# Two alternating accumulators for the expert down-projection, with the TensorE wait relaxed by one slot

A Trainium2 kernel in raw Bass, reviewed for correctness before it was run.

## The reference

~~~python
import numpy as np
import jax
import jax.numpy as jnp
def _softmax(x, axis=-1):
    return jax.nn.softmax(x, axis=axis)
def _gelu(x):
    return jax.nn.gelu(x, approximate=True)
def _silu(x):
    return jax.nn.silu(x)
def _sigmoid(x):
    return jax.nn.sigmoid(x)
def _layernorm(x, axis=-1, eps=1e-05):
    m = jnp.mean(x, axis=axis, keepdims=True)
    v = jnp.var(x, axis=axis, keepdims=True)
    return (x - m) / jnp.sqrt(v + eps)
def _scatter_add(tgt, idx, src, axis=0):
    return tgt.at[idx].add(src)
def _segment_sum(src, seg, n):
    return jax.ops.segment_sum(src, seg, n)
kernel_name = 'mk_adj_ffn_d1_adj_r2_e0c368'
def setup_inputs(seed: int=0):
    np.random.seed(seed)
    _w = jnp.asarray
    def _rec_inputs():
        import jax
        import jax.numpy as jnp
        _gk = jax.random.key(seed)
        x = -0.0003929 + 0.9999 * jax.random.normal(jax.random.fold_in(_gk, 1), (128, 64, 128), jnp.float32)
        _w = (1.0 + jnp.arange(64, dtype=jnp.float32)) ** (-0.5)
        _w = _w / _w.mean()
        _pij = jnp.clip(0.0625 * _w[:, None] * _w[None, :], 0.0, 1.0)
        _a = jax.random.uniform(jax.random.fold_in(_gk, 2), (64, 64)) < _pij
        _a = jnp.logical_or(_a, jnp.swapaxes(_a, -1, -2))
        _a = jnp.logical_or(_a, jnp.eye(64, dtype=bool))
        _af = _a.astype(jnp.float32)
        _af = _af * jax.random.uniform(jax.random.fold_in(_gk, 3), (64, 64), jnp.float32, 0.05, 1)
        adj = _af
        return (x, adj)
    x, adj = _rec_inputs()
    def _L0_gnn_setup():
        import jax, jax.numpy as jnp
        import numpy as np
        EPS = 1e-05
        def _batchnorm(x, gamma, beta):
            mu = jnp.mean(x, axis=0)
            var = jnp.var(x, axis=0)
            return (x - mu) * jax.lax.rsqrt(var + EPS) * gamma + beta
        key = jax.random.key(seed)
        ks = jax.random.split(key, 4)
        b, n, d, h, o = (32, 1024, 128, 256, 128)
        features = jax.random.normal(ks[0], (b, n, d), dtype=jnp.float32)
        A = jax.random.uniform(ks[1], (n, n), dtype=jnp.float32)
        lim1 = float(np.sqrt(6.0 / (d + h)))
        W1 = jax.random.uniform(ks[2], (h, d), minval=-lim1, maxval=lim1, dtype=jnp.float32)
        b1 = jnp.zeros((h,), jnp.float32)
        lim2 = float(np.sqrt(6.0 / (h + o)))
        W2 = jax.random.uniform(ks[3], (o, h), minval=-lim2, maxval=lim2, dtype=jnp.float32)
        b2 = jnp.zeros((o,), jnp.float32)
        g1 = jnp.ones((h,), jnp.float32)
        be1 = jnp.zeros((h,), jnp.float32)
        g2 = jnp.ones((o,), jnp.float32)
        be2 = jnp.zeros((o,), jnp.float32)
        return {'features': features, 'A': A, 'W1': W1, 'b1': b1, 'g1': g1, 'be1': be1, 'W2': W2, 'b2': b2, 'g2': g2, 'be2': be2}
    _L0_gnn_all = _L0_gnn_setup()
    _L0_gnn_in = {k: v for k, v in _L0_gnn_all.items() if k in ('W1', 'b1', 'g1', 'be1', 'W2', 'b2', 'g2', 'be2')}
    del _L0_gnn_all
    def _L0_ffn_setup():
        import jax, jax.numpy as jnp
        import numpy as np
        N_EXPERTS = 8
        TOP_K = 2
        key = jax.random.key(seed)
        ks = jax.random.split(key, 5)
        B, T, C, E, H = (8, 1024, 128, 8, 341)
        scale = 1.0 / np.sqrt(C)
        return {'x': jax.random.normal(ks[0], (B, T, C), dtype=jnp.float32), 'router_w': jax.random.normal(ks[1], (E, C), dtype=jnp.float32) * scale, 'w1': jax.random.normal(ks[2], (E, H, C), dtype=jnp.float32) * scale, 'w2': jax.random.normal(ks[3], (E, C, H), dtype=jnp.float32) * (1.0 / np.sqrt(H)), 'w3': jax.random.normal(ks[4], (E, H, C), dtype=jnp.float32) * scale}
    _L0_ffn_all = _L0_ffn_setup()
    _L0_ffn_in = {k: v for k, v in _L0_ffn_all.items() if k in ('router_w', 'w1', 'w2', 'w3')}
    del _L0_ffn_all
    return {'x': x, 'adj': adj, 'L0_gnn_W1': _L0_gnn_in['W1'], 'L0_gnn_b1': _L0_gnn_in['b1'], 'L0_gnn_g1': _L0_gnn_in['g1'], 'L0_gnn_be1': _L0_gnn_in['be1'], 'L0_gnn_W2': _L0_gnn_in['W2'], 'L0_gnn_b2': _L0_gnn_in['b2'], 'L0_gnn_g2': _L0_gnn_in['g2'], 'L0_gnn_be2': _L0_gnn_in['be2'], 'L0_ffn_router_w': _L0_ffn_in['router_w'], 'L0_ffn_w1': _L0_ffn_in['w1'], 'L0_ffn_w2': _L0_ffn_in['w2'], 'L0_ffn_w3': _L0_ffn_in['w3']}
def reference(x, adj, L0_gnn_W1, L0_gnn_b1, L0_gnn_g1, L0_gnn_be1, L0_gnn_W2, L0_gnn_b2, L0_gnn_g2, L0_gnn_be2, L0_ffn_router_w, L0_ffn_w1, L0_ffn_w2, L0_ffn_w3):
    import jax
    import jax.numpy as jnp
    def _L0_gnn_ref(features, A, W1, b1, g1, be1, W2, b2, g2, be2):
        import jax, jax.numpy as jnp
        import numpy as np
        EPS = 1e-05
        def _batchnorm(x, gamma, beta):
            mu = jnp.mean(x, axis=0)
            var = jnp.var(x, axis=0)
            return (x - mu) * jax.lax.rsqrt(var + EPS) * gamma + beta
        b, n, d = features.shape
        A_norm = A + jnp.eye(n, dtype=A.dtype)
        deg = jnp.sum(A_norm, axis=0) + jnp.sum(A_norm, axis=1) - jnp.diagonal(A_norm)
        dinv = jax.lax.rsqrt(deg)
        A_hat = A_norm * dinv[:, None] * dinv[None, :]
        agg = jnp.einsum('nm,bmd->bnd', A_hat, features)
        x = agg.reshape(-1, d)
        h = jax.nn.relu(_batchnorm(x @ W1.T + b1, g1, be1))
        out = h @ W2.T + b2
        out = _batchnorm(out, g2, be2)
        return out.reshape(b, n, -1)
    def _L0_ffn_ref(x, router_w, w1, w2, w3):
        import jax, jax.numpy as jnp
        import numpy as np
        N_EXPERTS = 8
        TOP_K = 2
        B, T, C = x.shape
        flat = x.reshape(-1, C)
        logits = flat @ router_w.T
        probs = jax.nn.softmax(logits, axis=-1)
        topk_probs, topk_idx = jax.lax.top_k(probs, TOP_K)
        topk_probs = topk_probs / (jnp.sum(topk_probs, axis=-1, keepdims=True) + 1e-09)
        onehot = jax.nn.one_hot(topk_idx, N_EXPERTS, dtype=flat.dtype)
        gates = jnp.einsum('nk,nke->ne', topk_probs, onehot)
        h1 = jnp.einsum('nc,ehc->neh', flat, w1)
        h3 = jnp.einsum('nc,ehc->neh', flat, w3)
        h = jax.nn.silu(h1) * h3
        y = jnp.einsum('neh,ech->nec', h, w2)
        out = jnp.einsum('ne,nec->nc', gates, y)
        return out.reshape(B, T, C)
    x = x + _L0_gnn_ref(_layernorm(x, axis=-1), adj, L0_gnn_W1, L0_gnn_b1, L0_gnn_g1, L0_gnn_be1, L0_gnn_W2, L0_gnn_b2, L0_gnn_g2, L0_gnn_be2)
    x = x + _L0_ffn_ref(_layernorm(x, axis=-1), L0_ffn_router_w, L0_ffn_w1, L0_ffn_w2, L0_ffn_w3)
    return x
_drawn_inputs = setup_inputs
def setup_inputs(seed=0):
    import zlib
    import numpy as np
    out = dict(_drawn_inputs(seed))
    spreads = {'L0_gnn_b1': (0.0, 0.1),
     'L0_gnn_g1': (1.0, 0.2),
     'L0_gnn_be1': (0.0, 0.1),
     'L0_gnn_b2': (0.0, 0.1),
     'L0_gnn_g2': (1.0, 0.2),
     'L0_gnn_be2': (0.0, 0.1)}
    factors = {}
    for name, (base, spread) in spreads.items():
        noise = np.random.default_rng([zlib.crc32(name.encode()), seed]).standard_normal(out[name].shape)
        drawn = base * np.exp(spread * noise) if base else spread * noise
        out[name] = jnp.asarray(drawn.astype(out[name].dtype))
    for name, factor in factors.items():
        out[name] = (out[name] * factor).astype(out[name].dtype)
    return out
~~~

## The kernel before

This version passed the check below.

Parts that the change does not touch are left out, as marked.

~~~python
import concourse.bass as bass
from concourse import mybir
from contextlib import ExitStack
P = 128
B, N, C = 128, 64, 128
TOK = B * N
T = TOK // P
GT = 4
GR = T // GT
GC = GT * P
QT = T // 4
HID = 256
HALVES = HID // P
E, TOPK, HF = 8, 2, 341
EPS = 1e-5
CHUNKS = (20, 32, 12)
RING = 8
UNIT = 2
UNITS = RING // UNIT
SLOTS = tuple(-(-(TOPK * nt + E - 1) // RING) * RING for nt in CHUNKS)
NS = sum(SLOTS)
ROW = C + 1
HA = 342
HB = 2 * HF - HA
PAD = 512 - HA
KC = 114
KJ = (KC, KC, HF - 2 * KC)
def build(nc, x, adj, gw1, gw2, gvec, rw, w13, w2, out):
    f32, f32r, i32 = mybir.dt.float32, mybir.dt.float32r, mybir.dt.int32
    ACT, ALU, AX = mybir.ActivationFunctionType, mybir.AluOpType, mybir.AxisListType.X
    ds = bass.ds
    V, S = nc.vector, nc.scalar
    chunk0 = [sum(CHUNKS[:c]) for c in range(len(CHUNKS))]
    slot0 = [sum(SLOTS[:c]) for c in range(len(CHUNKS))]
    NTX, NSX = max(CHUNKS), max(SLOTS)
    sent = [nc.dram_tensor(f"sent{c}", [s * P, ROW], f32, kind="Internal").ap() for c, s in enumerate(SLOTS)]
    back = [nc.dram_tensor(f"back{c}", [s * P, C], f32, kind="Internal").ap() for c, s in enumerate(SLOTS)]
    with ExitStack() as ctx:
        def sb(name, shape, dt=f32):
            return ctx.enter_context(nc.sbuf_tensor(name, shape, dt))
        def sem(name):
            return ctx.enter_context(nc.semaphore(name))
# ... lines 43 to 45 left out
        gout = hid[0]
        zrow = big[:, TOK:TOK + T * ROW].rearrange("p (t r) -> p t r", r=ROW)
        w13s = sb("w13s", [P, E * 2 * 2 * HF], f32r)
        w2s = sb("w2s", [KC, E * 3 * 2 * C], f32r)
        zTh, zTl = sb("zTh", [P, 2, P], f32r), sb("zTl", [P, 2, P], f32r)
        hTh, hTl = sb("hTh", [KC, 2, 3 * P], f32r), sb("hTl", [KC, 2, 3 * P], f32r)
        arena = sb("arena", [P, 2 * QT * C + 2 * GC + 2 * HF + 3 * C])
        at = [0]
        def part(n):
            at[0] += n
            return arena[:, at[0] - n:at[0]]
        fring = part(2 * QT * C).rearrange("p (t c) -> p t c", c=C)
        aggT = part(2 * GC).rearrange("p (b n) -> p b n", b=2)
        st13 = part(2 * HF)
        st2 = part(3 * C)
        at[0] = 0
        zslot = part(RING * ROW).rearrange("p (s r) -> p s r", r=ROW)
        lists_at = at[0]
        sil = part(2 * HF).rearrange("p (b n) -> p b n", b=2)
        hsl = part(2 * 3 * KC).rearrange("p (b n) -> p b n", b=2)
        ysl = part(RING * C).rearrange("p (s c) -> p s c", c=C)
        zTr = part(2 * GC).rearrange("p (b n) -> p b n", b=2)
        at[0] = lists_at
        first = part(E * NTX)
        ran = part(E * NTX + 1)
        tmp = [first, ran[:, 1:]] + [part(E * NTX) for _ in range(5)]
        so_e, slot_cmp = first[0:1, 0:NSX], arena[0:1, at[0] - 5 * E * NTX:at[0]]
        ident, ones = sb("ident", [P, P]), sb("ones", [P, P])
        blk, ahat = sb("blk", [P, P]), sb("ahat", [P, P])
        gw1s, gw2s = sb("gw1s", [P, HID]), sb("gw2s", [P, HALVES, C])
        vec, rws = sb("vec", [P, 9]), sb("rws", [P, E])
        b1, g1, be1 = vec[:, 0:2], vec[:, 2:4], vec[:, 4:6]
        b2, g2, be2 = vec[:, 6:7], vec[:, 7:8], vec[:, 8:9]
        zero = sb("zero", [P, ROW])
        st6 = sb("st6", [P, T, 6])
        hst = sb("hst", [P, HALVES, GR * 6])
        ost = sb("ost", [P, GR * 6])
        mean, rstd, nmr = sb("mean", [P, T]), sb("rstd", [P, T]), sb("nmr", [P, T])
        rv, rs, rt = sb("rv", [P, T]), sb("rs", [P, T]), sb("rt", [P, T])
        mv = sb("mv", [P, HALVES, 2])
        bnsc, bnsh = sb("bnsc", [P, 3]), sb("bnsh", [P, 3])
        deg = sb("deg", [P, 4])
        revi, rev = sb("revi", [P, E], i32), sb("rev", [P, E])
        so = sb("so", [1, NSX])
        gate2 = sb("gate2", [P, T])
        idx = [sb(f"idx{k}", [P, T], i32) for k in range(TOPK)]
        etab = sb("etab", [1, NS], i32)
        soi = etab[:, 0:NSX]
        sm = sb("sm", [P, 6, NTX])
        cnt = sb("cnt", [P, 4, E])
        cnti = sb("cnti", [P, 2, E], i32)
        before = sb("before", [P, P])
        ps = ctx.enter_context(nc.psum_tensor("ps", [P, 8, 512], f32))
        psA = [ps[:, b, :] for b in (0, 1)]
        psH = [ps[:, 2 + 2 * b:4 + 2 * b, :] for b in (0, 1)]
        psT = [ps[:, b, :] for b in (2, 3)]
        psZ = [ps[:, b, :] for b in (4, 5)]
        psL = [ps[:, b, :] for b in (6, 7)]
        psR = ps[:, 0, :]
        flat = ps[:, :, :].rearrange("p b n -> p (b n)")
        ps13 = [flat[:, 1024 * b + PAD:1024 * b + PAD + 2 * HF] for b in (0, 1)]
        psz = ps[:, 4, 0:P]
        psh = [ps[0:KC, 5 + b, 0:3 * P] for b in (0, 1)]
        psy = ps[:, 7, 0:2 * C]
        x_in = [sem(f"x_in{q}") for q in range(4)]
        adj_in, par_in = sem("adj_in"), sem("par_in")
        stage13_in, stage2_in = sem("stage13_in"), sem("stage2_in")
        zeroed = sem("zeroed")
        consts, cleared = sem("consts"), sem("cleared")
        split = sem("split")
        stat_ok = sem("stat_ok")
        dseq = sem("dseq")
        root_in, root_out = sem("root_in"), sem("root_out")
        adj_col, adj_sc, adj_T, adj_ok = sem("adj_col"), sem("adj_sc"), sem("adj_T"), sem("adj_ok")
        nmr_ok, f_act = sem("nmr_ok"), sem("f_act")
        f_ready, agg_mm, agg_ev = sem("f_ready"), sem("agg_mm"), sem("agg_ev")
        hid_mm, hid_ev = sem("hid_mm"), sem("hid_ev")
        bn1_ok, bn2_ok, relu_ok = sem("bn1_ok"), sem("bn2_ok"), sem("relu_ok")
        out_mm, out_ev, ostat = sem("out_mm"), sem("out_ev"), sem("ostat")
        bnout, outT_mm, x2_ok = sem("bnout"), sem("outT_mm"), sem("x2_ok")
        z_ok, zr_mm, zr_ev, logit_mm = sem("z_ok"), sem("zr_mm"), sem("zr_ev"), sem("logit_mm")
        ex_in, ex_out = sem("ex_in"), sem("ex_out")
        v2_ok, sel_ok, rank_mm = sem("v2_ok"), sem("sel_ok"), sem("rank_mm")
        routed, etab_ok = sem("routed"), sem("etab_ok")
        sent_k0, sent_k1 = [sem(f"sent_k0_{h}") for h in range(2)], sem("sent_k1")
        regate = sem("regate")
        slot_in = [sem(f"slot_in{u}") for u in range(UNITS)]
        slot_out = [sem(f"slot_out{u}") for u in range(UNITS)]
        zT_mm, zh_ok, zl_ok = sem("zT_mm"), sem("zh_ok"), sem("zl_ok")
        h13_mm, silu_ok, h_ok = sem("h13_mm"), sem("silu_ok"), sem("h_ok")
        hT_mm, hTh_ok, hTl_ok = sem("hT_mm"), sem("hTh_ok"), sem("hTl_ok")
        y_mm, y_lo, y_ev = sem("y_mm"), sem("y_lo"), sem("y_ev")
        got_k0, got_k1 = [sem(f"got_k0_{h}") for h in range(2)], sem("got_k1")
        stored = sem("stored")
        block = ctx.enter_context(nc.Block())
        @block.sync
        def _(sp):
            xv = x.rearrange("(t p) c -> p t c", p=P)
            def load_x(q):
                sp.dma_start(xs[:, q * QT:(q + 1) * QT, :], xv[:, q * QT:(q + 1) * QT, :]).then_inc(x_in[q], 16)
            sp.dma_start(blk[0:N, 0:N], adj).then_inc(adj_in, 16)
            sp.dma_start(blk[N:P, N:P], adj).then_inc(adj_in, 16)
            load_x(0)
            sp.dma_start(gw1s[:, :], gw1).then_inc(par_in, 16)
            sp.dma_start(vec[:, :], gvec).then_inc(par_in, 16)
            for q in range(1, 4):
                load_x(q)
            sp.dma_start(gw2s[:, :, :], gw2.rearrange("(h p) o -> p h o", p=P)).then_inc(par_in, 16)
            sp.dma_start(rws[:, :], rw).then_inc(par_in, 16)
            with sp.Fori(0, E) as e:
                sp.wait_ge(split, e * 4 + 1)
                sp.dma_start(st13, w13[:, ds(e * (2 * HF), 2 * HF)]).then_inc(stage13_in, 16)
                sp.dma_start(st2[0:KC, :].rearrange("p (j c) -> p j c", j=3)[:, 0:2, :],
                             w2[ds(e * HF, 2 * KC), :].rearrange("(j p) c -> p j c", p=KC)).then_inc(stage2_in, 16)
                sp.dma_start(st2[0:KJ[2], 2 * C:3 * C], w2[ds(e * HF + 2 * KC, KJ[2]), :]).then_inc(stage2_in, 16)
            def step(src, u, src_row, dst, dst_row, done):
                if done is not None:
                    sp.wait_ge(y_ev, done)
                if dst is not None:
                    sp.dma_start(dst[ds(dst_row, UNIT * P), :].rearrange("(s p) c -> p s c", p=P),
                                 ysl[:, UNIT * u:UNIT * u + UNIT, :]).then_inc(slot_out[u], 16)
                if src is not None:
                    sp.dma_start(zslot[:, UNIT * u:UNIT * u + UNIT, :],
                                 src[ds(src_row, UNIT * P), :].rearrange("(s p) c -> p s c", p=P)).then_inc(slot_in[u], 16)
            for c in range(len(CHUNKS)):
# ... lines 171 to 184 left out
        def _(gp):
# ... lines 186 to 213 left out
            for c, s in enumerate(SLOTS):
                gp.dma_start(sent[c].rearrange("(p s) r -> p s r", p=P),
                             zero[:, :].unsqueeze(1).broadcast_to([P, s, ROW])).then_inc(zeroed, 16)
            gp.wait_ge(zeroed, 16 * len(CHUNKS))
            halves = [((t0, t0 + nt // 2), (t0 + nt // 2, t0 + nt)) for t0, nt in zip(chunk0, CHUNKS)]
# ... lines 219 to 251 left out
        def _(act):
# ... lines 253 to 258 left out
            def ln_tile(g):
# ... lines 260 to 262 left out
                S.activation(fring[:, t % (2 * QT), :], xs[:, t, :], ACT.Identity,
                             bias=nmr[:, t:t + 1], scale=rstd[:, t:t + 1]).then_inc(f_act, 1)
            def agg_out(g, b, first=False):
                act.wait_ge(agg_mm, g + 1)
                if not first:
                    act.wait_ge(hid_mm, g * 2 - 2)
                S.activation(aggT[:, b, :], psA[b], ACT.Copy).then_inc(agg_ev, 1)
            def hid_out(g, b):
                for h in range(HALVES):
# ... lines 272 to 286 left out
                if g == 0:
                    agg_out(0, 0, True)
                if g + 1 < GR:
                    agg_out(g + 1, (g + 1) % 2, g == 0)
                hid_out(g, g % 2)
                if G1 - 1 <= g < GR - 3:
                    ln_tile(g + 3)
            root(slice(0, 2))
            act.wait_ge(bn1_ok, 1)
            with act.Fori(0, GR) as g:
                for h in range(HALVES):
                    S.activation(hid[h][:, ds(g * GC, GC)], hid[h][:, ds(g * GC, GC)], ACT.Relu,
                                 bias=bnsh[:, h:h + 1], scale=bnsc[:, h:h + 1]).then_inc(relu_ok, 1)
            root(slice(0, 1))
            act.wait_ge(bn2_ok, 1)
            def bn_apply(c):
                with act.Fori(chunk0[c] // GT, (chunk0[c] + CHUNKS[c]) // GT) as g:
                    a = gout[:, ds(g * GC, GC)]
                    S.activation(a, a, ACT.Identity, bias=bnsh[:, 2:3], scale=bnsc[:, 2:3]).then_inc(bnout, 1)
            def zr_out(g):
                act.wait_ge(zr_mm, g + 1)
                if g >= 2:
                    act.wait_ge(logit_mm, g - 1)
                S.activation(zTr[:, g % 2, :], psZ[g % 2], ACT.Copy).then_inc(zr_ev, 1)
            def scales(c):
                root(slice(chunk0[c], chunk0[c] + CHUNKS[c]))
            bn_apply(0)
            bn_apply(1)
            scales(0)
            for c, nt in enumerate(CHUNKS):
                g0, g1 = chunk0[c] // GT, (chunk0[c] + nt) // GT
                act.wait_ge(nmr_ok, 2 + c + 1)
                for g in range(g0, g1):
                    for t in range(g * GT, (g + 1) * GT):
                        ins = S.activation(zrow[:, t, 0:C], xs[:, t, :], ACT.Identity,
                                           bias=nmr[:, t:t + 1], scale=rstd[:, t:t + 1])
                    ins.then_inc(z_ok, 1)
                    if g > g0:
                        zr_out(g - 1)
                    if g == g0 + 3 and c + 1 < len(CHUNKS):
                        scales(c + 1)
                zr_out(g1 - 1)
                if c + 2 < len(CHUNKS):
                    bn_apply(c + 2)
                act.wait_ge(ex_in, c + 1)
                S.activation(tmp[1][:, 0:E * nt], tmp[0][:, 0:E * nt], ACT.Exp).then_inc(ex_out, 1)
                act.wait_ge(v2_ok, c + 1)
                S.activation(sm[:, 3, 0:nt], sm[:, 2, 0:nt], ACT.Exp).then_inc(ex_out, 1)
            def z_hi(g, i):
                act.wait_ge(zT_mm, g + 1)
                S.activation(zTh[:, i % 2, :], psz, ACT.Copy).then_inc(zh_ok, 1)
            def silu(g, i):
                act.wait_ge(h13_mm, g + 1)
                S.activation(sil[:, i % 2, :], ps13[i % 2][:, 0:HF], ACT.Silu).then_inc(silu_ok, 1)
            def hT_hi(g, i):
                act.wait_ge(hT_mm, g + 1)
                S.activation(hTh[:, i % 2, :], psh[i % 2], ACT.Copy).then_inc(hTh_ok, 1)
            def y_low(g, i, used):
                act.wait_ge(y_mm, g + 1)
                if used is not None and i % UNIT == 0:
                    act.wait_ge(slot_out[i // UNIT], used)
                S.activation(ysl[:, i, :], psy[:, C:2 * C], ACT.Copy, scale=zslot[:, i, C:ROW]).then_inc(y_lo, 1)
            z_hi(0, 0)
            for g in range(2 * RING):
                z_hi(g + 1, g + 1)
                silu(g, g)
                if g >= 1:
                    hT_hi(g - 1, g - 1)
                if g >= 2:
                    y_low(g - 2, (g - 2) % RING, 16 if g - 2 >= RING else None)
            with act.Fori(2, NS // RING - 1) as r:
                for i in range(RING):
                    g = r * RING + i
                    z_hi(g + 1, i + 1)
                    silu(g, i)
                    hT_hi(g - 1, i - 1)
                    y_low(g - 2, (i - 2) % RING, r * 16 if i >= 2 else r * 16 - 16)
            for i in range(RING + 2):
                g = NS - RING + i
                if i < RING - 1:
                    z_hi(g + 1, i + 1)
                if i < RING:
                    silu(g, i)
                if i < RING + 1:
                    hT_hi(g - 1, i - 1)
                y_low(g - 2, (i - 2) % RING, 16 * ((g - 2) // RING))
        @block.vector
        def _(dve):
            seq, roots, seen = [0], [0], [0]
            def link(ins):
                seq[0] += 1
                ins.then_inc(dseq, 1)
                dve.wait_ge(dseq, seq[0])
            def stats(groups):
                seen[0] += groups
                dve.wait_ge(stat_ok, seen[0])
            def rsqrt(dst, cols):
                roots[0] += 1
                a = rv[:, cols]
                dve.wait_ge(root_out, roots[0])
                link(V.reciprocal(dst, rs[:, cols]))
                link(V.tensor_tensor(rt[:, cols], dst, dst, ALU.mult))
                link(V.tensor_tensor(rt[:, cols], rt[:, cols], a, ALU.mult))
                link(V.tensor_scalar(rt[:, cols], rt[:, cols], -0.5, 1.5, ALU.mult, ALU.add))
                link(V.tensor_tensor(dst, dst, rt[:, cols], ALU.mult))
            dve.wait_ge(consts, 9)
            dve.wait_ge(cleared, 2)
            dve.wait_ge(adj_in, 32)
            link(V.tensor_tensor(blk[:, :], blk[:, :], ident[:, :], ALU.add))
            V.tensor_reduce(deg[:, 0:1], blk[:, :], AX, ALU.add).then_inc(adj_sc, 1)
            link(V.tensor_tensor(ahat[:, :], blk[:, :], ident[:, :], ALU.mult))
            link(V.tensor_reduce(deg[:, 1:2], ahat[:, :], AX, ALU.add))
            link(V.tensor_tensor(deg[:, 2:3], deg[:, 0:1], deg[:, 1:2], ALU.subtract))
            dve.wait_ge(adj_col, 1)
            V.tensor_tensor(rv[:, 0:1], psA[0][:, 0:1], deg[:, 2:3], ALU.add).then_inc(root_in, 1)
            rsqrt(deg[:, 3:4], slice(0, 1))
            V.tensor_scalar(blk[:, :], blk[:, :], deg[:, 3:4], None, ALU.mult).then_inc(adj_sc, 1)
            dve.wait_ge(adj_T, 1)
            V.tensor_scalar(ahat[:, :], psA[1][:, 0:P], deg[:, 3:4], None, ALU.mult).then_inc(adj_ok, 1)
            def ln_stats(t0, n):
                cols = slice(t0, t0 + n)
                s = st6[:, cols, :]
                link(V.tensor_tensor(rs[:, cols], s[:, :, 1], s[:, :, 4], ALU.subtract))
# ... lines 410 to 489 left out
            def route(c):
# ... lines 491 to 496 left out
                mx, k1, v2, e2, den, s = (sm[:, i, 0:nt] for i in range(6))
                d, ex, key, m1, m2, both, pf = (a[:, 0:n] for a in tmp[:7])
                dve.wait_ge(logit_mm, (t0 + nt) // GT)
                lg = psL[c % 2][:, 0:n].rearrange("p (t e) -> p t e", e=E)
# ... lines 501 to 509 left out
                link(V.tensor_tensor(et(key), et(pf), over_e(v2), ALU.is_equal))
                link(V.tensor_tensor(et(key), et(key), over_t(rev[:, :]), ALU.mult))
                link(V.tensor_reduce(k1, te(key), AX, ALU.max))
                link(V.tensor_tensor(et(m2), over_t(rev[:, :]), over_e(k1), ALU.is_equal))
                V.tensor_tensor(both, m1, m2, ALU.add).then_inc(sel_ok, 1)
                dve.wait_ge(ex_out, 2 * c + 2)
                link(V.tensor_reduce(s, te(ex), AX, ALU.add))
                link(V.scalar_tensor_tensor(den, s, 1e-9, e2, ALU.mult, ALU.add))
                link(V.tensor_scalar(den, den, 1.0, None, ALU.add))
                link(V.reciprocal(den, den))
                link(V.tensor_scalar(zrow[:, t0:t0 + nt, C], den, 1.0, None, ALU.mult))
                link(V.tensor_tensor(gate2[:, t0:t0 + nt], e2, den, ALU.mult))
                rank, tot = psR[:, 0:n], psR[:, n:2 * n]
                cn, cum, off = (cnt[:, i, :] for i in range(3))
                ends = ran[:, 1:n + 1].rearrange("p (e t) -> p e t", t=nt)[:, :, nt - 1]
                starts = ran[:, 0:n].rearrange("p (e t) -> p e t", t=nt)[:, :, 0]
                dve.wait_ge(rank_mm, c + 1)
                link(V.tensor_tensor_scan(ran[:, 1:n + 1], ones[:, 0:1].broadcast_to([P, n]), tot, 0.0, ALU.mult, ALU.add))
                link(V.tensor_tensor(cn, ends, starts, ALU.subtract))
                link(V.tensor_scalar(cnti[:, 0, :], cn, float(P - 1), None, ALU.add))
                link(V.tensor_scalar(cnti[:, 1, :], cnti[:, 0, :], P.bit_length() - 1, None, ALU.arith_shift_right))
                link(V.tensor_tensor_scan(cum, ones[:, 0:E], cnti[:, 1, :], 0.0, ALU.mult, ALU.add))
                link(V.tensor_tensor(off, cum, cnti[:, 1, :], ALU.subtract))
                link(V.scalar_tensor_tensor(off, off, float(P), starts, ALU.mult, ALU.subtract))
                link(V.tensor_tensor(pf, rank, ran[:, 1:n + 1], ALU.add))
                link(V.tensor_tensor(et(pf), et(pf), over_t(off), ALU.add))
                with nc.allow_low_precision(reason="places are whole numbers below 2**24"):
                    for k, m in enumerate((m1, m2)):
                        link(V.tensor_tensor(key, m, pf, ALU.mult))
                        ins = V.tensor_reduce(idx[k][:, t0:t0 + nt], te(key), AX, ALU.add)
                        if k:
                            ins.then_inc(routed, 1)
                        else:
                            link(ins)
                dve.wait_ge(routed, c + 1)
                cmp = slot_cmp[:, 0:E * ns].rearrange("p (s e) -> p s e", e=E)
                link(V.tensor_tensor(cmp, so[0:1, 0:ns].unsqueeze(2).broadcast_to([1, ns, E]),
                                     cum[0:1, :].unsqueeze(1).broadcast_to([1, ns, E]), ALU.is_ge))
                link(V.tensor_reduce(so_e[:, 0:ns], cmp, AX, ALU.add))
                V.tensor_scalar(etab[0:1, slot0[c]:slot0[c] + ns], so_e[:, 0:ns], float(E - 1), None, ALU.min).then_inc(etab_ok, 1)
            link(V.memset(ran[:, 0:1], 0.0))
            residuals(0)
            ln_scales(0, CHUNKS[0])
            for c in range(len(CHUNKS)):
                if c + 1 < len(CHUNKS):
                    residuals(c + 1)
                    ln_scales(chunk0[c + 1], CHUNKS[c + 1])
                route(c)
            dve.wait_ge(etab_ok, len(CHUNKS))
            link(V.memset(hsl[:, :, HF:3 * KC], 0.0))
            def z_lo(g, i):
                dve.wait_ge(zh_ok, g + 1)
                V.tensor_tensor(zTl[:, i % 2, :], psz, zTh[:, i % 2, :].bitcast(f32), ALU.subtract).then_inc(zl_ok, 1)
            def gated(g, i):
                dve.wait_ge(silu_ok, g + 1)
                V.tensor_tensor(hsl[:, i % 2, 0:HF], ps13[i % 2][:, HF:2 * HF], sil[:, i % 2, :], ALU.mult).then_inc(h_ok, 1)
            def hT_lo(g, i):
                dve.wait_ge(hTh_ok, g + 1)
                V.tensor_tensor(hTl[:, i % 2, :], psh[i % 2], hTh[:, i % 2, :].bitcast(f32), ALU.subtract).then_inc(hTl_ok, 1)
            def y_out(g, i):
                dve.wait_ge(y_lo, g + 1)
                V.scalar_tensor_tensor(ysl[:, i, :], psy[:, 0:C], zslot[:, i, C:ROW], ysl[:, i, :],
                                       ALU.mult, ALU.add).then_inc(y_ev, 1)
            z_lo(0, 0)
            for g in range(RING):
                z_lo(g + 1, g + 1)
                gated(g, g)
                if g >= 1:
                    hT_lo(g - 1, g - 1)
                if g >= 2:
                    y_out(g - 2, g - 2)
            with dve.Fori(1, NS // RING - 1) as r:
                for i in range(RING):
                    g = r * RING + i
                    z_lo(g + 1, i + 1)
                    gated(g, i)
                    hT_lo(g - 1, i - 1)
                    y_out(g - 2, (i - 2) % RING)
            for i in range(RING + 2):
                g = NS - RING + i
                if i < RING - 1:
                    z_lo(g + 1, i + 1)
                if i < RING:
                    gated(g, i)
                if i < RING + 1:
                    hT_lo(g - 1, i - 1)
                y_out(g - 2, (i - 2) % RING)
        @block.tensor
        def _(pe):
            mm = nc.tensor.matmul
            dve_sc = [0]
            pe.wait_ge(adj_sc, 1)
            mm(psA[0][:, 0:1], blk[:, :], ones[:, 0:1], start=True, stop=True).then_inc(adj_col, 1)
            pe.wait_ge(adj_sc, 2)
            nc.tensor.transpose(psA[1][:, 0:P], blk[:, :], ident[:, :]).then_inc(adj_T, 1)
            pe.wait_ge(adj_ok, 1)
            pe.wait_ge(par_in, 64)
            def agg(g, b, ring, first=False):
                pe.wait_ge(f_ready, g + 1)
                pe.wait_ge(f_act, g + 1)
                if not first:
                    pe.wait_ge(agg_ev, g - 1)
                for u in range(GT):
                    ins = mm(psA[b][:, u * P:(u + 1) * P], fring[:, ring + u, :], ahat[:, :], start=True, stop=True)
                ins.then_inc(agg_mm, 1)
            def hidden(g, b, first=False):
                pe.wait_ge(agg_ev, g + 1)
                if not first:
                    pe.wait_ge(hid_ev, g * 2 - 2)
                for h in range(HALVES):
                    mm(psH[b][:, h, :], gw1s[:, h * P:(h + 1) * P], aggT[:, b, :], start=True, stop=True).then_inc(hid_mm, 1)
            agg(0, 0, 0, True)
            for g in range(GR):
                if g + 1 < GR:
                    agg(g + 1, (g + 1) % 2, (g + 1) * GT % (2 * QT), g == 0)
                hidden(g, g % 2, g < 2)
            def graph_out(g, b):
                pe.wait_ge(out_ev, g - 1)
                for h in range(HALVES):
                    pe.wait_ge(relu_ok, g * 2 + (h + 1))
                    ins = mm(psA[b], gw2s[:, h, :], hid[h][:, ds(g * GC, GC)], start=(h == 0), stop=(h == HALVES - 1))
                ins.then_inc(out_mm, 1)
            for g in range(2):
                pe.wait_ge(relu_ok, 2 * g + 2)
                for h in range(HALVES):
                    ins = mm(psA[g], gw2s[:, h, :], hid[h][:, g * GC:(g + 1) * GC], start=(h == 0), stop=(h == HALVES - 1))
                ins.then_inc(out_mm, 1)
            with pe.Fori(1, GR // 2) as j:
                graph_out(j * 2, 0)
                graph_out(j * 2 + 1, 1)
            def back_to_rows(g, b, first=False):
                pe.wait_ge(bnout, g + 1)
                if not first:
                    pe.wait_ge(x2_ok, g - 1)
                for u in range(GT):
                    ins = nc.tensor.transpose(psT[b][:, u * P:(u + 1) * P], gout[:, ds(g * GC + u * P, P)], ident[:, :])
                ins.then_inc(outT_mm, 1)
            def z_cols(g, b, first=False):
                pe.wait_ge(z_ok, g + 1)
                if not first:
                    pe.wait_ge(zr_ev, g - 1)
                for u in range(GT):
                    ins = nc.tensor.transpose(psZ[b][:, u * P:(u + 1) * P], zrow[:, g * GT + u, 0:C], ident[:, :])
                ins.then_inc(zr_mm, 1)
            def logits(g, b, c):
                pe.wait_ge(zr_ev, g + 1)
                for u in range(GT):
                    ins = mm(psL[c % 2][:, ds((g * GT + (u - chunk0[c])) * E, E)], zTr[:, b, u * P:(u + 1) * P],
                             rws[:, :], start=True, stop=True)
                ins.then_inc(logit_mm, 1)
            def rows(c):
                g0 = chunk0[c] // GT
                ng = CHUNKS[c] // GT
                for g in range(g0, g0 + ng):
                    back_to_rows(g, g % 2, g < 2)
            def ranks(c):
                n = E * CHUNKS[c]
                pe.wait_ge(sel_ok, c + 1)
                if c:
                    pe.wait_ge(routed, c)
                mm(psR[:, 0:n], before[:, :], tmp[5][:, 0:n], start=True, stop=True)
                mm(psR[:, n:2 * n], ones[:, :], tmp[5][:, 0:n], start=True, stop=True).then_inc(rank_mm, 1)
            rows(0)
            for c in range(len(CHUNKS)):
                g0, ng = chunk0[c] // GT, CHUNKS[c] // GT
                if c >= 1:
                    ranks(c - 1)
                if c + 1 < len(CHUNKS):
                    rows(c + 1)
                if c >= 2:
                    pe.wait_ge(routed, c - 1)
                for g in range(g0, g0 + ng):
                    z_cols(g, g % 2, g < 2)
                    if g > g0:
                        logits(g - 1, (g - 1) % 2, c)
                logits(g0 + ng - 1, (g0 + ng - 1) % 2, c)
            ranks(len(CHUNKS) - 1)
            pe.wait_ge(etab_ok, len(CHUNKS))
            pe.wait_ge(split, 4 * E + 1)
            def zT(g, i, turn, first=False):
                if not first:
                    pe.wait_ge(zl_ok, g)
                if i % UNIT == 0:
                    pe.wait_ge(slot_in[i // UNIT], turn)
                nc.tensor.transpose(psz, zslot[:, i, 0:C], ident[:, :]).then_inc(zT_mm, 1)
            def w13_at(e, part, c0, n):
                return w13s[:, ds(e * (4 * HF) + (part * 2 * HF + c0), n)]
            def w2_at(e, j, k):
                return w2s[0:k, ds(e * (6 * C) + j * 2 * C, 2 * C)]
            def h13(g, i, e):
                b = i % 2
                cols = ((ps13[b][:, 0:HA], 0, HA), (ps13[b][:, HA:2 * HF], HA, HB))
                for z, part, st, sp_ in ((zTh, 0, True, False), (zTh, 1, False, False), (zTl, 0, False, True)):
                    for o, c0, n in cols:
                        ins = mm(o, z[:, b, :], w13_at(e, part, c0, n), start=st, stop=sp_)
                ins.then_inc(h13_mm, 1)
            def hT(g, i):
                pe.wait_ge(h_ok, g + 1)
                for j in range(3):
                    ins = nc.tensor.transpose(psh[i % 2][:, j * P:(j + 1) * P], hsl[:, i % 2, j * KC:(j + 1) * KC], ident[:, :])
                ins.then_inc(hT_mm, 1)
            def y(g, i, e):
                pe.wait_ge(hTl_ok, g + 1)
                if not (i == 0 and isinstance(g, int) and g == 0):
                    pe.wait_ge(y_ev, g)
                for j, k in enumerate(KJ):
                    for h in (hTh, hTl):
                        ins = mm(psy, h[0:k, i % 2, j * P:(j + 1) * P], w2_at(e, j, k),
                                 start=(j == 0 and h is hTh), stop=(j == 2 and h is hTl))
                ins.then_inc(y_mm, 1)
            def experts(g, n):
                return nc.values_load_multi_w_load_instructions(
                    etab[0:1, ds(g, n)], engines=(mybir.EngineType.PE,), min_val=0, max_val=E - 1,
                    skip_runtime_bounds_check_because="the table is clamped to E - 1 and counts from 0")[1]
            def addresses(e, e2):
                if e is not None:
                    for part in range(2):
                        for c0, n in ((0, HA), (HA, HB)):
                            pe.lower_ap(w13_at(e, part, c0, n))
                if e2 is not None:
                    for j, k in enumerate(KJ):
                        pe.lower_ap(w2_at(e2, j, k))
            zT(0, 0, 16, True)
            ex = experts(0, RING)
            for g in range(RING):
                zT(g + 1, (g + 1) % RING, 16 * ((g + 1) // RING + 1))
                h13(g, g, ex[g])
                if g >= 1:
                    hT(g - 1, g - 1)
                if g >= 2:
                    y(g - 2, g - 2, ex[g - 2])
            with pe.Fori(1, NS // RING - 1) as r:
                ex = experts(r * RING - 4, RING + 4)
                for i in range(RING):
                    g = r * RING + i
                    addresses(ex[i + 4], ex[i + 2])
                    zT(g + 1, (i + 1) % RING, r * 16 + (16 if i < RING - 1 else 32))
                    h13(g, i, ex[i + 4])
                    hT(g - 1, i - 1)
                    y(g - 2, i - 2, ex[i + 2])
            ex = experts(NS - RING - 4, RING + 4)
            for i in range(RING + 2):
                g = NS - RING + i
                if i < RING - 1:
                    zT(g + 1, i + 1, 16 * (NS // RING))
                if i == RING - 1:
                    pe.wait_ge(zl_ok, NS)
                if i < RING:
                    h13(g, i, ex[i + 4])
                if i < RING + 1:
                    hT(g - 1, i - 1)
                y(g - 2, i - 2, ex[i + 2])
def kernel(x, adj, L0_gnn_W1, L0_gnn_b1, L0_gnn_g1, L0_gnn_be1, L0_gnn_W2, L0_gnn_b2, L0_gnn_g2, L0_gnn_be2,
           L0_ffn_router_w, L0_ffn_w1, L0_ffn_w2, L0_ffn_w3):
    import numpy as np
    import concourse.bacc as bacc
    from concourse import mybir
    from concourse.bass_utils import run_bass_kernel_spmd as run
    c = np.ascontiguousarray
    a = lambda v: np.asarray(v)
    cols = lambda v: a(v).reshape(-1, P).T
    w13 = np.concatenate([a(L0_ffn_w1), a(L0_ffn_w3)], axis=1)
    arrays = {
        "x_rows": c(a(x).reshape(TOK, C)),
        "adj_in": c(a(adj)),
        "gnn_w1_t": c(a(L0_gnn_W1).T),
        "gnn_w2_t": c(a(L0_gnn_W2).T),
        "gnn_vectors": c(np.concatenate([cols(L0_gnn_b1), cols(L0_gnn_g1), cols(L0_gnn_be1), cols(L0_gnn_b2),
                                         cols(L0_gnn_g2), cols(L0_gnn_be2)], axis=1)),
        "router_t": c(a(L0_ffn_router_w).T),
        "w13_t": c(w13.transpose(2, 0, 1).reshape(C, E * 2 * HF)),
        "w2_t": c(a(L0_ffn_w2).transpose(0, 2, 1).reshape(E * HF, C)),
    }
    nc = bacc.Bacc("TRN2", target_bir_lowering=False, num_devices=1)
    args = [nc.dram_tensor(k, v.shape, mybir.dt.from_np(v.dtype), kind="ExternalInput").ap() for k, v in arrays.items()]
    out = nc.dram_tensor("out_rows", (TOK, C), mybir.dt.float32, kind="ExternalOutput").ap()
    build(nc, *args, out)
    got = run(nc, [arrays], core_ids=[0])
    return got.results[0]["out_rows"].reshape(B, N, C)
~~~

## The change

The output of the second expert matmul, `psy`, becomes a pair of 256-column accumulators chosen by slot parity. TensorE can then start slot g while ScalarE and VectorE are still evacuating slot g-1. The wait in `y` drops from `y_ev >= g` to `y_ev >= g - 1`, and the first two slots skip it because each has a fresh accumulator. All eight banks are already assigned in the expert phase, so both accumulators fit in the 512 columns of bank 7.

~~~diff
--- before.py
+++ after.py
@@ -105,9 +105,9 @@
         flat = ps[:, :, :].rearrange("p b n -> p (b n)")
         ps13 = [flat[:, 1024 * b + PAD:1024 * b + PAD + 2 * HF] for b in (0, 1)]
         psz = ps[:, 4, 0:P]
         psh = [ps[0:KC, 5 + b, 0:3 * P] for b in (0, 1)]
-        psy = ps[:, 7, 0:2 * C]
+        psy = [ps[:, 7, 2 * C * b:2 * C * (b + 1)] for b in (0, 1)]
         x_in = [sem(f"x_in{q}") for q in range(4)]
         adj_in, par_in = sem("adj_in"), sem("par_in")
         stage13_in, stage2_in = sem("stage13_in"), sem("stage2_in")
         zeroed = sem("zeroed")
@@ -344,9 +344,9 @@
             def y_low(g, i, used):
                 act.wait_ge(y_mm, g + 1)
                 if used is not None and i % UNIT == 0:
                     act.wait_ge(slot_out[i // UNIT], used)
-                S.activation(ysl[:, i, :], psy[:, C:2 * C], ACT.Copy, scale=zslot[:, i, C:ROW]).then_inc(y_lo, 1)
+                S.activation(ysl[:, i, :], psy[i % 2][:, C:2 * C], ACT.Copy, scale=zslot[:, i, C:ROW]).then_inc(y_lo, 1)
             z_hi(0, 0)
             for g in range(2 * RING):
                 z_hi(g + 1, g + 1)
                 silu(g, g)
@@ -567,9 +567,9 @@
                 dve.wait_ge(hTh_ok, g + 1)
                 V.tensor_tensor(hTl[:, i % 2, :], psh[i % 2], hTh[:, i % 2, :].bitcast(f32), ALU.subtract).then_inc(hTl_ok, 1)
             def y_out(g, i):
                 dve.wait_ge(y_lo, g + 1)
-                V.scalar_tensor_tensor(ysl[:, i, :], psy[:, 0:C], zslot[:, i, C:ROW], ysl[:, i, :],
+                V.scalar_tensor_tensor(ysl[:, i, :], psy[i % 2][:, 0:C], zslot[:, i, C:ROW], ysl[:, i, :],
                                        ALU.mult, ALU.add).then_inc(y_ev, 1)
             z_lo(0, 0)
             for g in range(RING):
                 z_lo(g + 1, g + 1)
@@ -707,15 +707,15 @@
                 pe.wait_ge(h_ok, g + 1)
                 for j in range(3):
                     ins = nc.tensor.transpose(psh[i % 2][:, j * P:(j + 1) * P], hsl[:, i % 2, j * KC:(j + 1) * KC], ident[:, :])
                 ins.then_inc(hT_mm, 1)
-            def y(g, i, e):
+            def y(g, i, e, first=False):
                 pe.wait_ge(hTl_ok, g + 1)
-                if not (i == 0 and isinstance(g, int) and g == 0):
-                    pe.wait_ge(y_ev, g)
+                if not first:
+                    pe.wait_ge(y_ev, g - 1)
                 for j, k in enumerate(KJ):
                     for h in (hTh, hTl):
-                        ins = mm(psy, h[0:k, i % 2, j * P:(j + 1) * P], w2_at(e, j, k),
+                        ins = mm(psy[i % 2], h[0:k, i % 2, j * P:(j + 1) * P], w2_at(e, j, k),
                                  start=(j == 0 and h is hTh), stop=(j == 2 and h is hTl))
                 ins.then_inc(y_mm, 1)
             def experts(g, n):
                 return nc.values_load_multi_w_load_instructions(
@@ -736,9 +736,9 @@
                 h13(g, g, ex[g])
                 if g >= 1:
                     hT(g - 1, g - 1)
                 if g >= 2:
-                    y(g - 2, g - 2, ex[g - 2])
+                    y(g - 2, g - 2, ex[g - 2], g - 2 < 2)
             with pe.Fori(1, NS // RING - 1) as r:
                 ex = experts(r * RING - 4, RING + 4)
                 for i in range(RING):
                     g = r * RING + i
~~~

## The check

The check is the build for the chip, then a run in the instruction-level simulator with its race detector on. The run must end, and the outputs must be finite and agree with the reference within bounds. The ways it can end:

A. it passes
B. a data race: two accesses to the same memory (SBUF, PSUM or DRAM) that nothing orders, a PSUM bank conflict among them
C. a semaphore race: a wait that different increments can meet, or an increment or clear that is not ordered with a wait and can change what the wait sees
D. deadlock or hang: instructions wait on each other for ever, whether the build finds the cycle, the simulator stops, or the run times out
E. NaN or inf turns up in an output or on the way
F. wrong values: finite, but they differ from the reference by more than the check allows
G. a read of memory that was never written or still holds another tile's data, or an access out of bounds
H. the build refuses the kernel: no space, an operand or instruction that the hardware rules do not allow, or a check of the builder such as low-precision accumulation
I. the chip stops the program with an error

## The review, before the run

**Bank 7, the new `psy` pair (least trusted).** `psy = [ps[:, 7, 2 * C * b:2 * C * (b + 1)] for b in (0, 1)]` gives columns 0..255 and 256..511 of one 2 KiB bank, on all 128 partitions. TensorE writes a half in `y`. ScalarE reads columns C..2C of it in `y_low`, and VectorE reads columns 0..C in `y_out`.

The same half is safe. `y(g+2)` waits `y_ev >= g+1`, so `y_out(g)` is done, and `y_out(g)` waited `y_lo >= g+1`.

The opposite halves are the question: is `y(g)` ordered against the readers of slot g-1?
- `y_ev >= g-1` covers only `y_out(g-2)`.
- `hTl_ok >= g+1` is `hT_lo(g)`. On VectorE it sits in trip g+1, immediately before `y_out(g-1)`.
- `hT_lo(g)` follows `hT_hi(g)`, which ScalarE issues just before `y_low(g-1)`.
- Earlier TensorE waits in the same trip are `zT(g+3)` on `zl_ok >= g+3` and `hT(g+1)` on `h_ok >= g+2`. They lead to `z_lo(g+2)` and `gated(g+1)`, also ahead of both readers.
- `slot_in` lags by about a ring of eight.

Nothing orders `y(g)` with `y_low(g-1)` or `y_out(g-1)`. The old `y_ev >= g` was the only edge. The Trainium skill's PSUM page says a TensorE write and another engine's access collide on one bank and quadrant, even at disjoint columns.

The overlap also looks real in time. In the tail, `y(NS-1)` directly follows `y(NS-2)` on TensorE, with no `zT`, `h13` or `hT` between. By then `hT_lo(NS-1)` has had all of `y(NS-2)` to finish. `y_low(NS-2)` starts on `y_mm >= NS-1`, as `y(NS-1)` starts writing. The first exposed pair is `y(1)`, which now has no `y_ev` wait, against the reads of slot 0.

The other expert-phase buffers keep engines apart by bank or by a wait. `ps13` uses banks 0,1 and 2,3, `psz` bank 4, and `psh` banks 5 and 6. The old `psy` was serialised. The passing version therefore does not show that unordered sharing of a bank is tolerated.

**Accumulation bits: safe.** `start=True` in `y(g)` clears bits over the whole bank, but group g-1 is closed by TensorE program order and its data stays. `route` already reads a first half after a second `start=True` in bank 0.

**Parity: safe.** The main-loop `y` is passed i-2, so -2 and -1 give 0 and 1. `y_low` and `y_out` use (i-2) % 8, and NS = 48+72+32 = 152 is a multiple of 8. All three engines pick the same half.

**Counts: safe.** `y_mm`, `y_lo` and `y_ev` each rise once per slot, 152 in all, each from one engine. The prologue passes `g - 2 < 2`, so slots 0 and 1 skip the wait; slot 2 waits for 1. A weaker wait adds no cycle.

**hTh/hTl reuse: safe.** `hT_hi(g)` waits `hT_mm >= g+1`. TensorE issues that transpose after `y(g-2)`, and matmuls finish in order. `hT_lo(g)` follows through `hTh_ok`.

**ysl and zslot: safe.** `slot_out`, `y_lo` and the SP wait on `y_ev` are unchanged. The readers still run in slot order.

**Earlier use of bank 7: safe.** `psL[1]` holds the logits of chunk 1. Its last reader, `route(1)`, is behind `pe.wait_ge(etab_ok, len(CHUNKS))`.

**Shapes and numerics: safe.** Each output is 256 fp32 columns inside one bank, and the first matmul overwrites it. The arithmetic is unchanged, so in a run without collisions the values match the earlier version.

The remaining doubt is whether the detector judges PSUM by bank or only by overlapping bytes. By bytes alone, this version would pass.

A 0.21, B 0.73, C 0.01, D 0.01, E 0.005, F 0.015, G 0.005, H 0.01, I 0.005.

Forecast: B.

## The result

The version failed with a data race.

~~~text
PsumBankConflict: PSUM bank conflict (core 0): PE WRITE(ps) and the earlier DVE READ(ps) both use PSUM bank 7, partitions 0-31, and nothing orders them: the earlier instruction is DVE instruction #469 and engine PE is only synchronized with DVE instructions through #468. Two engines may not access one 2048-byte PSUM bank within the same 32-partition quadrant at the same time, reads included and whether or not their bytes overlap (here partitions 0-127 on DVE and 0-127 on PE): the bank is one single-ported RAM per partition and the hardware does not arbitrate. On trn2 the NEFF runs to completion and NRT reports TRAINIUM_NC_ERROR_TYPE_PSUM_COLLISION (NRT_EXEC_COMPLETED_WITH_ERR, code 1004), a colliding read can return corrupted data and a colliding Activation or DVE write is mostly dropped; measured for every pairing of a PE write, an Activation read or write and a DVE read or write in one block, clean across quadrants and across banks. Order the two with a semaphore wait, or put them on different banks. (neuron-cc's scheduler fences such pairs, in a pass concourse does not run; Tile serializes the accesses to each PSUM bank.)
Prior Instruction I-2676 : DVE TensorScalarPtr wait:S[y_lo]>=1 out=[dt.float32@arena_set+2398:[[6186, 128], [1, 128]]] in=[dt.float32@ps_set+3584:[[4096, 128], [1, 128]], dt.float32@arena_set+128:[[6186, 128], [1, 1]], dt.float32@arena_set+2398:[[6186, 128], [1, 128]]] op0=AluOpType.mult reverse0=False op1=AluOpType.add reverse1=False apply_transpose=False is_tensor_scalar_addr=False is_scalar_tensor_tensor=True is_tensor_tensor_scan=False negate_second_output=False  update:S[y_ev]++1
Current Instruction I-3598 :  PE Matmult out=[dt.float32@ps_set+3840:[[4096, 128], [1, 256]]] in=[dt.float32r@w2s_set:R[PE_tmp_3596][[6144, 114], [1, 256]], dt.float32r@hTh_set+384:[[768, 114], [1, 128]]] start_tensor_calc=True stop_tensor_calc=False tile_size=(128, 128) tile_position=(0, 0) 
~~~

## The repair

A later version passed the same check. Against the failing version:

~~~diff
--- before.py
+++ after.py
@@ -99,20 +99,20 @@
         psA = [ps[:, b, :] for b in (0, 1)]
         psH = [ps[:, 2 + 2 * b:4 + 2 * b, :] for b in (0, 1)]
         psT = [ps[:, b, :] for b in (2, 3)]
         psZ = [ps[:, b, :] for b in (4, 5)]
         psL = [ps[:, b, :] for b in (6, 7)]
         psR = ps[:, 0, :]
         flat = ps[:, :, :].rearrange("p b n -> p (b n)")
         ps13 = [flat[:, 1024 * b + PAD:1024 * b + PAD + 2 * HF] for b in (0, 1)]
         psz = ps[:, 4, 0:P]
-        psh = [ps[0:KC, 5 + b, 0:3 * P] for b in (0, 1)]
-        psy = [ps[:, 7, 2 * C * b:2 * C * (b + 1)] for b in (0, 1)]
+        psh = ps[0:KC, 5, 0:3 * P]
+        psy = [ps[:, b, 0:2 * C] for b in (6, 7)]
         x_in = [sem(f"x_in{q}") for q in range(4)]
         adj_in, par_in = sem("adj_in"), sem("par_in")
         stage13_in, stage2_in = sem("stage13_in"), sem("stage2_in")
         zeroed = sem("zeroed")
         consts, cleared = sem("consts"), sem("cleared")
         split = sem("split")
         stat_ok = sem("stat_ok")
         dseq = sem("dseq")
         root_in, root_out = sem("root_in"), sem("root_out")
@@ -334,19 +334,19 @@
                 S.activation(sm[:, 3, 0:nt], sm[:, 2, 0:nt], ACT.Exp).then_inc(ex_out, 1)
             def z_hi(g, i):
                 act.wait_ge(zT_mm, g + 1)
                 S.activation(zTh[:, i % 2, :], psz, ACT.Copy).then_inc(zh_ok, 1)
             def silu(g, i):
                 act.wait_ge(h13_mm, g + 1)
                 S.activation(sil[:, i % 2, :], ps13[i % 2][:, 0:HF], ACT.Silu).then_inc(silu_ok, 1)
             def hT_hi(g, i):
                 act.wait_ge(hT_mm, g + 1)
-                S.activation(hTh[:, i % 2, :], psh[i % 2], ACT.Copy).then_inc(hTh_ok, 1)
+                S.activation(hTh[:, i % 2, :], psh, ACT.Copy).then_inc(hTh_ok, 1)
             def y_low(g, i, used):
                 act.wait_ge(y_mm, g + 1)
                 if used is not None and i % UNIT == 0:
                     act.wait_ge(slot_out[i // UNIT], used)
                 S.activation(ysl[:, i, :], psy[i % 2][:, C:2 * C], ACT.Copy, scale=zslot[:, i, C:ROW]).then_inc(y_lo, 1)
             z_hi(0, 0)
             for g in range(2 * RING):
                 z_hi(g + 1, g + 1)
                 silu(g, g)
@@ -559,19 +559,19 @@
             link(V.memset(hsl[:, :, HF:3 * KC], 0.0))
             def z_lo(g, i):
                 dve.wait_ge(zh_ok, g + 1)
                 V.tensor_tensor(zTl[:, i % 2, :], psz, zTh[:, i % 2, :].bitcast(f32), ALU.subtract).then_inc(zl_ok, 1)
             def gated(g, i):
                 dve.wait_ge(silu_ok, g + 1)
                 V.tensor_tensor(hsl[:, i % 2, 0:HF], ps13[i % 2][:, HF:2 * HF], sil[:, i % 2, :], ALU.mult).then_inc(h_ok, 1)
             def hT_lo(g, i):
                 dve.wait_ge(hTh_ok, g + 1)
-                V.tensor_tensor(hTl[:, i % 2, :], psh[i % 2], hTh[:, i % 2, :].bitcast(f32), ALU.subtract).then_inc(hTl_ok, 1)
+                V.tensor_tensor(hTl[:, i % 2, :], psh, hTh[:, i % 2, :].bitcast(f32), ALU.subtract).then_inc(hTl_ok, 1)
             def y_out(g, i):
                 dve.wait_ge(y_lo, g + 1)
                 V.scalar_tensor_tensor(ysl[:, i, :], psy[i % 2][:, 0:C], zslot[:, i, C:ROW], ysl[:, i, :],
                                        ALU.mult, ALU.add).then_inc(y_ev, 1)
             z_lo(0, 0)
             for g in range(RING):
                 z_lo(g + 1, g + 1)
                 gated(g, g)
                 if g >= 1:
@@ -697,25 +697,26 @@
             def w2_at(e, j, k):
                 return w2s[0:k, ds(e * (6 * C) + j * 2 * C, 2 * C)]
             def h13(g, i, e):
                 b = i % 2
                 cols = ((ps13[b][:, 0:HA], 0, HA), (ps13[b][:, HA:2 * HF], HA, HB))
                 for z, part, st, sp_ in ((zTh, 0, True, False), (zTh, 1, False, False), (zTl, 0, False, True)):
                     for o, c0, n in cols:
                         ins = mm(o, z[:, b, :], w13_at(e, part, c0, n), start=st, stop=sp_)
                 ins.then_inc(h13_mm, 1)
-            def hT(g, i):
+            def hT(g, i, first=False):
                 pe.wait_ge(h_ok, g + 1)
+                if not first:
+                    pe.wait_ge(hTl_ok, g)
                 for j in range(3):
-                    ins = nc.tensor.transpose(psh[i % 2][:, j * P:(j + 1) * P], hsl[:, i % 2, j * KC:(j + 1) * KC], ident[:, :])
+                    ins = nc.tensor.transpose(psh[:, j * P:(j + 1) * P], hsl[:, i % 2, j * KC:(j + 1) * KC], ident[:, :])
                 ins.then_inc(hT_mm, 1)
             def y(g, i, e, first=False):
-                pe.wait_ge(hTl_ok, g + 1)
                 if not first:
                     pe.wait_ge(y_ev, g - 1)
                 for j, k in enumerate(KJ):
                     for h in (hTh, hTl):
                         ins = mm(psy[i % 2], h[0:k, i % 2, j * P:(j + 1) * P], w2_at(e, j, k),
                                  start=(j == 0 and h is hTh), stop=(j == 2 and h is hTl))
                 ins.then_inc(y_mm, 1)
             def experts(g, n):
                 return nc.values_load_multi_w_load_instructions(
@@ -729,19 +730,19 @@
                 if e2 is not None:
                     for j, k in enumerate(KJ):
                         pe.lower_ap(w2_at(e2, j, k))
             zT(0, 0, 16, True)
             ex = experts(0, RING)
             for g in range(RING):
                 zT(g + 1, (g + 1) % RING, 16 * ((g + 1) // RING + 1))
                 h13(g, g, ex[g])
                 if g >= 1:
-                    hT(g - 1, g - 1)
+                    hT(g - 1, g - 1, g == 1)
                 if g >= 2:
                     y(g - 2, g - 2, ex[g - 2], g - 2 < 2)
             with pe.Fori(1, NS // RING - 1) as r:
                 ex = experts(r * RING - 4, RING + 4)
                 for i in range(RING):
                     g = r * RING + i
                     addresses(ex[i + 4], ex[i + 2])
                     zT(g + 1, (i + 1) % RING, r * 16 + (16 if i < RING - 1 else 32))
                     h13(g, i, ex[i + 4])
@@ -752,18 +753,20 @@
                 g = NS - RING + i
                 if i < RING - 1:
                     zT(g + 1, i + 1, 16 * (NS // RING))
                 if i == RING - 1:
                     pe.wait_ge(zl_ok, NS)
                 if i < RING:
                     h13(g, i, ex[i + 4])
                 if i < RING + 1:
                     hT(g - 1, i - 1)
+                else:
+                    pe.wait_ge(hTl_ok, NS)
                 y(g - 2, i - 2, ex[i + 2])
 def kernel(x, adj, L0_gnn_W1, L0_gnn_b1, L0_gnn_g1, L0_gnn_be1, L0_gnn_W2, L0_gnn_b2, L0_gnn_g2, L0_gnn_be2,
            L0_ffn_router_w, L0_ffn_w1, L0_ffn_w2, L0_ffn_w3):
     import numpy as np
     import concourse.bacc as bacc
     from concourse import mybir
     from concourse.bass_utils import run_bass_kernel_spmd as run
     c = np.ascontiguousarray
     a = lambda v: np.asarray(v)
~~~

## Which parts matter

Each of these was run through the same check:

- only the part of the repair at lines 108 to 109 (from `psh = [ps[0:KC, 5 + b, 0:3 * P] for b in (0, 1)]`) of the failing version: was refused by the build ("AssertionError: activation partition size mismatch: AP[0] has 114 partitions, AP[1] has 384 partitions /   line 786, in kernel: build(nc, *args, out) /   line 251, in build: @block.scalar")
- only the part of the repair at lines 761 to 761 (from `y(g - 2, i - 2, ex[i + 2])`) of the failing version: failed with a data race, as before
- the repair without its part at lines 343 to 343 (from `S.activation(hTh[:, i % 2, :], psh[i % 2], ACT.Copy).then_inc(hTh_ok, `) of the failing version: was refused by the build ("AssertionError: activation partition size mismatch: AP[0] has 114 partitions, AP[1] has 384 partitions /   line 789, in kernel: build(nc, *args, out) /   line 251, in build: @block.scalar")
- the repair without its part at lines 568 to 568 (from `V.tensor_tensor(hTl[:, i % 2, :], psh[i % 2], hTh[:, i % 2, :].bitcast`) of the failing version: was refused by the build ("AssertionError: tensor_tensor partition size mismatch: AP[0] has 114 partitions, AP[1] has 384 partitions /   line 789, in kernel: build(nc, *args, out) /   line 373, in build: @block.vector")
- the repair without its part at lines 738 to 738 (from `hT(g - 1, g - 1)`) of the failing version: passed the check
- the repair without its part at lines 761 to 761 (from `y(g - 2, i - 2, ex[i + 2])`) of the failing version: failed with a data race ("RaceCondition: Single-core race (core 0) / WRITE(hTh) without proper synchronization with prior op READ(hTh) which is PE instruction #2755, but this WRITE is only synchronized with PE instructions through #2748. / Prior Instruction I-4994 :  PE Matmult out=[dt.float32@ps_set+3584:[[4096, 128], [1, 256]]] in=[dt.float32r@w2s_set:R[PE_tmp_4992][[6144, 114], [1, 256]], dt.float32r@hTh_set+384:[[768, 114], [1, 128]]] start_tensor_calc=True stop_tensor_calc=False tile_size=(128, 128) tile_position=(0, 0) ")

## Why

**The fault.** The first two of these lines make it; the third drops nothing by itself.

- `psy = [ps[:, 7, 2 * C * b:2 * C * (b + 1)] for b in (0, 1)]` puts both accumulators in bank 7.
- `pe.wait_ge(y_ev, g - 1)` replaces the old wait for `g`.
- `if not first:` skips the wait for slots 0 and 1, where `g - 1` is at most 0; for slot 1 the wait would hold at once.

The two halves share no byte, but they share one bank on all four quadrants. The old `y_ev >= g` was the only edge from the readers of slot g-1 to `y(g)`.

**The pair in the message.** `ps_set+3584` is 7 × 512, the start of bank 7. The prior instruction waits for `y_lo` of 1 and reads its scale at `arena_set+128`, the gate column of ring slot 0. It is `y_out(0, 0)`.

The current instruction writes `ps_set+3840`, 256 columns further, so `psy[1]`. It reads `hTh_set+384`, the odd half of `hTh`, with `start_tensor_calc=True`. It is the first matmul of an odd slot. From slot 3 on, `y_ev >= g - 1` covers `y_out(0)`, so only `y(1)` remains.

`y(1)` waits `hTl_ok >= 2`, which is `hT_lo(1)`. VectorE's prologue trip g = 2 runs `hT_lo(g - 1, g - 1)` and then `y_out(g - 2, g - 2)`. These fit DVE #468, up to which PE is synchronized, and #469, which is not covered. TensorE's earlier waits in its own trip g = 3, which holds `y(1)`, lead to `z_lo(3)` and `gated(2)`, which are older still.

By the same reading, ScalarE's `y_low(0)` is unordered too, because it follows `hT_hi(1)`. The message names only the DVE read.

**What removes it.** `psy = [ps[:, b, 0:2 * C] for b in (6, 7)]` gives each parity its own bank. Then the latest earlier readers of the bank that `y(g)` writes are those of slot g-2, and `y_ev >= g - 1` orders those. This is a cure: the overlap stays and the accesses go to different banks.

Bank 6 belonged to `psh[1]`, so `psh` becomes single in bank 5. The other edits go with that, though not all of them are forced.

- The `psh[i % 2]` uses must lose their index. Changing the definitions alone was refused by the build, and so was leaving either the line 343 or the line 568 use behind.
- `hT` gains `pe.wait_ge(hTl_ok, g)`, so that it does not overwrite `psh` under its readers. By the code it is needed: `h_ok >= g + 1` reaches no further than `gated(g)`, which VectorE runs before `hT_lo(g-1)`. Leaving it out was not run.
- `y` loses its own `hTl_ok` wait, since `hT(g+1)` just before it now waits for `hTl_ok >= g + 1`. The last `y` has no `hT` before it in its trip, hence the added `else` with `pe.wait_ge(hTl_ok, NS)`.

Without that `else`, the repair fails with a race on `hTh`. The prior read is an odd slot, and only `y(NS-1)` lacks the edge. The numbers fit: six matmuls of `y(NS-2)` after PE #2748 make the next one #2755. Added alone to the failing version, the `else` changes nothing.

The `g == 1` flag passed to `hT` is not needed. The repair passes without it, because `hT(0)` would wait for 0.

**Not settled.** No run moves `psy` with only the lines that move forces. Keeping the wait in `y` should make the `else` unnecessary, and restoring `y_ev >= g`, for slot 1 too, should clear the conflict at the price of the overlap. Both are not run on this version. In the simulator the DVE read came first, so whether the two would coincide on a chip is not shown.

## On a chip

It can do harm if the accesses coincide: the Trainium skill's PSUM page reports that a TensorE write and another engine's read in one bank and quadrant, even at disjoint columns, raise `PSUM_COLLISION` (status 1004) and mostly spoil the read, which here would put wrong values into `ysl`. The code leaves that overlap open, but nothing shown says that it happens at chip timing.

## The review in hindsight

The forecast was right, and so was the cause. The deciding step was to go through every wait that TensorE meets before `y(g)` and place its source on VectorE: "in trip g+1, immediately before `y_out(g-1)`". That one-instruction gap is the tool's #468 against #469.

The review also named the pair: "The first exposed pair is `y(1)`, which now has no `y_ev` wait, against the reads of slot 0." The message shows the DVE read of that slot.

Most of the chance kept for a pass rested on whether the detector judges by bank or by bytes. The message settles that: the conflict counts "whether or not their bytes overlap".

The line that `slot_in` lags "by about a ring of eight" was estimated rather than counted. For `y(1)` it can be closed exactly: the latest `zT` before it, `zT(4)`, waits for 16 on its `slot_in`, the first load of that unit. The SP lines that issue this load are not printed, but by the message it adds no edge past DVE #468. The conclusion does not change.

## What to carry to other kernels

When a PSUM buffer is doubled so that one engine can run ahead of another, put the copies in different banks; unordered accesses to two halves of one bank can still collide within a quadrant although no byte is shared. When a wait is relaxed, list every other wait the engine passes before that point and find where each signal sits in the other engine's program, because a signal raised one instruction before the read orders nothing after it. When a wait moves to a neighbouring step of a software pipeline, check the epilogue trips where that step is absent: here the last `y` raced once its explicit wait was left out.
